# A change to a kernel

A Trainium2 kernel in raw Bass for eight cores. Each change is traced through the code before it is run; then its result is given, and at the end why.

## The inputs

From the reference program:

~~~python
kernel_name = 'mk_xattn_ffn_d1_seqx_r8_41d876'
~~~

The reference program's inputs, by name, type and shape, before any split over the cores:

~~~text
x: float32 [4, 256, 256]
ctx_1024: float32 [4, 256, 128]
L0_xattn_in_proj_w: float32 [256, 128]
L0_xattn_conv_w: float32 [256, 4]
L0_xattn_conv_b: float32 [256]
L0_xattn_x_proj_w: float32 [40, 256]
L0_xattn_dt_proj_w: float32 [256, 8]
L0_xattn_dt_proj_b: float32 [256]
L0_xattn_A_log: float32 [256, 16]
L0_xattn_D: float32 [256]
L0_ffn_wg: float32 [8, 256]
L0_ffn_gate_w: float32 [8, 256, 512]
L0_ffn_up_w: float32 [8, 256, 512]
L0_ffn_down_w: float32 [8, 512, 256]
L0_ffn_shared_gate_w: float32 [256, 512]
L0_ffn_shared_up_w: float32 [256, 512]
L0_ffn_shared_down_w: float32 [512, 256]
~~~

## The kernel

This version passes the check below. Parts that the changes do not touch are left out, as marked.

~~~python
from contextlib import ExitStack
import concourse.bass as bass
from concourse import mybir
F32 = mybir.dt.float32
F32R = mybir.dt.float32r
BF16 = mybir.dt.bfloat16
ALU = mybir.AluOpType
ACT = mybir.ActivationFunctionType
AX_X = mybir.AxisListType.X
P = 128
CORES = 8
B = 4
L = 256
OWN = 128
WIN = 2 * OWN
DM = 128
H = 256
KH = H // P
NS = 16
DR = 8
DC = 4
I = 512
IC = I // P
E = 8
EPS = 1e-5
BC = 2 * NS
R_HIGH, R_DT, R_MID, R_LOW = range(0, P, 2 * NS)
SHARED = E
NG = 4
GROUPS = NS // NG
UNITS = [(k, g) for k in range(KH) for g in range(GROUPS)]
BLOCKS = WIN // P
KINDS = 3
GATE, UP, DOWN = range(KINDS)
TAP_ORDER = [(0, 1), (0, 2), (1, 1), (0, 3), (1, 2), (1, 3)]
MAT = KH * I
EXPERTS = [SHARED] + list(range(E))
STEPS = len(EXPERTS)
RAW = 8
SPLIT = 11
BEFORE = 9
ROUND_AHEAD = 1
SPLIT_AHEAD = 1
assert IC * H == MAT and WIN == L and BLOCKS == 2
def use_order():
    order = []
    for i in range(STEPS + 2):
        if i < STEPS:
            order += [(i, GATE), (i, UP)]
        if i >= 2:
            order.append((i - 2, DOWN))
    return order
ORDER = use_order()
MATS = len(ORDER)
PLACE = {m: n for n, m in enumerate(ORDER)}
ON_VECTOR = {15, 19, 23}
C_CTX = 0
C_INW = C_CTX + DC - 1 + WIN
C_TAPS = C_INW + H
C_CONVB = C_TAPS + KH * DC
C_FIRST = C_CONVB + KH
C_XPW = C_FIRST
C_IDENT = C_XPW + KH * (P + NS)
C_SEL = C_IDENT + P
C_LIVE = C_SEL + NS
C_ALOG = C_LIVE + 1
C_D = C_ALOG + KH * NS
C_RANK = C_D + KH
C_WG = C_RANK + E
C_END = C_WG + KH * E
def build(nc, xz, xo, params, dt_w, weights, out):
    with ExitStack() as stack:
        def sb(name, shape, dt=F32):
            return stack.enter_context(nc.sbuf_tensor(name, shape, dt))
        def sem(name):
            return stack.enter_context(nc.semaphore(name))
        par = sb("par", [P, C_END])
        dtw = sb("dtw", [DR + 1, H])
        xz_sb = sb("xz_sb", [P, KH, H])
        xo_sb = sb("xo_sb", [P, H])
        w_raw = [sb(f"w_raw{i}", [P, MAT]) for i in range(RAW)]
        w_hi = [sb(f"w_hi{i}", [P, MAT], F32R) for i in range(SPLIT)]
        w_lo = [sb(f"w_lo{i}", [P, MAT], F32R) for i in range(SPLIT)]
        ctx = par[:, C_CTX:C_INW]
        in_w = par[:, C_INW:C_TAPS]
        taps = par[:, C_TAPS:C_CONVB].rearrange("p (k j) -> p k j", k=KH)
        conv_b = par[:, C_CONVB:C_FIRST]
        xp_w = par[:, C_XPW:C_IDENT].rearrange("p (k c) -> p k c", k=KH)
        ident = par[:, C_IDENT:C_SEL]
        live = par[:, C_LIVE:C_ALOG]
        a_log = par[:, C_ALOG:C_D]
        d_skip = par[:, C_D:C_RANK]
        rank = par[:, C_RANK:C_WG]
        wg = par[:, C_WG:C_END].rearrange("p (k e) -> p k e", k=KH)
        filler = sb("filler", [P, I], BF16)
        eps = sb("eps", [P, 1])
        sel = sb("sel", [P, NS], BF16)
        live_half = sb("live_half", [P, 1])
# ... lines 99 to 134 left out
        half_scale = sb("half_scale", [P, 1])
        x1 = sb("x1", [P, H])
        xc = sb("xc", [P, H])
        xc_t = sb("xc_t", [P, KH, P])
        xc_hi = sb("xc_hi", [P, KH, P], F32R)
        xc_lo = sb("xc_lo", [P, KH, P], F32R)
        small = sb("small", [P, 7])
        pick = sb("pick", [P, E])
        pick2 = sb("pick2", [P, E])
        both = sb("both", [P, E])
        wts = sb("wts", [P, E + 1])
        def flat(buf, i):
            return buf[:, :, :].rearrange("p n t -> p (n t)")[:, i * I:(i + 1) * I]
        tanh_g = [flat(decay[0], i) for i in range(2)]
        gated = [flat(decay[1], i) for i in range(2)]
        hid = [flat(state[0], i) for i in range(2)]
        hid_hi = [sb(f"hid_hi{i}", [P, IC, P], F32R) for i in range(2)]
        hid_lo = [sb(f"hid_lo{i}", [P, IC, P], F32R) for i in range(2)]
        result = sb("result", [P, H])
        ps_drive = [stack.enter_context(nc.psum_tensor(f"drives{i}", [P, 2 * I], F32)) for i in range(2)]
        bank = [ps_drive[i // 2][:, i % 2 * I:(i % 2 + 1) * I] for i in range(4)]
        bank += [stack.enter_context(nc.psum_tensor(f"bank{i}", [P, I], F32))[:, :] for i in range(4, 8)]
        ps_conv = bank[0:2]
        ps_xdbl = bank[0]
        ps_ut = bank[1].rearrange("p (k b c) -> p k b c", k=KH, b=BLOCKS)
        ps_tanh_z = bank[2][:, 0:H].rearrange("p (k t) -> p k t", k=KH)
        ps_filler = bank[3]
        ps_step = [bank[4 + k][:, 0:BLOCKS * P].rearrange("p (b c) -> p b c", b=BLOCKS) for k in range(KH)]
        ps_c = bank[4]
        ps_gt = bank[5][:, H:]
        ps_y = [bank[5], bank[6]]
        ps_bt = bank[7][:, 0:BLOCKS * NS]
        ps_delta = bank[6:8]
        ps_filler_late = bank[1]
        ps_xct = bank[2:4]
        ps_logits = bank[3][:, 0:E]
        ps_shifted = bank[3][:, 32:32 + E]
        ps_prob = bank[3][:, 64:64 + E]
        ps_rest = bank[3][:, 96:96 + E]
        ps_one1 = bank[3][:, 128:128 + E]
        ps_gate = bank[0:2]
        ps_up = bank[4:6]
        ps_hid = bank[6:8]
        ps_out = bank[2][:, 0:H]
        par_in, par2_in, dtw_in = sem("par_in"), sem("par2_in"), sem("dtw_in")
        xz_in, xo_in = sem("xz_in"), sem("xo_in")
        w_in = [sem(f"w_in{i}") for i in range(RAW)]
        out_stored = sem("out_stored")
        filler_set, eps_set, ones_set, zeros_set = sem("filler_set"), sem("eps_set"), sem("ones_set"), sem("zeros_set")
        sel_done, live_done = sem("sel_done"), sem("live_done")
        a_exp_done, a_neg_done = sem("a_exp_done"), sem("a_neg_done")
        d_half_done, diag_d_done = sem("d_half_done"), sem("diag_d_done")
        xin_done, tap0_done = sem("xin_done"), sem("tap0_done")
        taps_done = [sem(f"taps_done{k}") for k in range(KH)]
        tanh_u_done, u_done = sem("tanh_u_done"), sem("u_done")
        xdbl_done, bt_done, ut_done = sem("xdbl_done"), sem("bt_done"), sem("ut_done")
        dt_rows_done, rows_hi_done, row_rest_done, rows_done = sem("dt_rows_done"), sem("rows_hi_done"), sem("row_rest_done"), sem("rows_done")
        b_t_done, diag_b_done = sem("b_t_done"), sem("diag_b_done")
        dtp_done, abs_done, exp_done, step_w_done, ln_done = sem("dtp_done"), sem("abs_done"), sem("exp_done"), sem("step_w_done"), sem("ln_done")
        q_done, t_done, delta_done, du_done, turned_done = sem("q_done"), sem("t_done"), sem("delta_done"), sem("du_done"), sem("turned_done")
        decay_done, drive_done, scan_done, c_done = sem("decay_done"), sem("drive_done"), sem("scan_done"), sem("c_done")
        part_done, y_done = sem("part_done"), sem("y_done")
        zstats_link, zmv_done, zn_link, z_done = sem("zstats_link"), sem("zmv_done"), sem("zn_link"), sem("z_done")
        vneg_done, shift_done, tanh_z_done, gate2_done = sem("vneg_done"), sem("shift_done"), sem("tanh_z_done"), sem("gate2_done")
        root_done, lnv_done, rstd_done = sem("root_done"), sem("lnv_done"), sem("rstd_done")
        gt_done, gate_t_done = sem("gt_done"), sem("gate_t_done")
        xo_sum_done, gated_y_done, sum0_done, mean_done = sem("xo_sum_done"), sem("gated_y_done"), sem("sum0_done"), sem("mean_done")
        xc_done, xc_stats_done, mv_done, var_done = sem("xc_done"), sem("xc_stats_done"), sem("mv_done"), sem("var_done")
        xct_done, xc_hi_done, xc_lo_done, xc_t_done, x1_done = sem("xct_done"), sem("xc_hi_done"), sem("xc_lo_done"), sem("xc_t_done"), sem("x1_done")
        post_link, half_scale_done = sem("post_link"), sem("half_scale_done")
        logits_done, shifted_done, prob_done = sem("logits_done"), sem("shifted_done"), sem("prob_done")
        route_link = sem("route_link")
        one1_done, sum_done, share_done = sem("one1_done"), sem("sum_done"), sem("share_done")
        w_hi_done, lo_pool, lo_vector, mat_used = sem("w_hi_done"), sem("lo_pool"), sem("lo_vector"), sem("mat_used")
        tanh_done, gated_done, hid_done = sem("tanh_done"), sem("gated_done"), sem("hid_done")
        hidt_done, hid_hi_done, hid_lo_done = sem("hidt_done"), sem("hid_hi_done"), sem("hid_lo_done")
        result_done = sem("result_done")
        def lo_ready(n):
            if n in ON_VECTOR:
                return lo_vector, sum(m in ON_VECTOR for m in range(n + 1))
            return lo_pool, sum(m not in ON_VECTOR for m in range(n + 1))
        block = stack.enter_context(nc.Block())
        @block.sync
        def _(sp):
            sp.dma_start(par[:, 0:C_FIRST], params[:, 0:C_FIRST]).then_inc(par_in, 16)
            sp.dma_start(par[:, C_FIRST:], params[:, C_FIRST:]).then_inc(par2_in, 16)
            sp.dma_start(dtw[:, :], dt_w).then_inc(dtw_in, 16)
            sp.dma_start(xo_sb[:, :], xo).then_inc(xo_in, 16)
            for n, (i, m) in enumerate(ORDER):
                if n >= RAW:
                    sp.wait_ge(*lo_ready(n - RAW))
                sp.dma_start(w_raw[n % RAW][:, :], weights[EXPERTS[i], m]).then_inc(w_in[n % RAW], 16)
            sp.wait_ge(result_done, 1)
            sp.dma_start(out, result[:, :]).then_inc(out_stored, 16)
            sp.wait_ge(out_stored, 16)
        @block.tensor
        def _(pe):
            def keep_warm(count, bank_of=ps_filler, cols=I):
                for _ in range(count):
                    nc.tensor.matmul(bank_of[:, 0:cols], filler[:, 0:P], filler[:, 0:cols], start=True, stop=True)
            pe.wait_ge(filler_set, 1)
            keep_warm(9)
            pe.wait_ge(par_in, 16)
            for k in range(KH):
                nc.tensor.matmul(ps_conv[k][:, 0:DC - 1 + WIN], in_w[:, k * P:(k + 1) * P], ctx,
                                 start=True, stop=True).then_inc(xin_done, 1)
            for k, j in TAP_ORDER:
                pe.wait_ge(taps_done[k], j)
                keep_warm(2, cols=3 * P)
            def turn_u(k):
                for b in range(BLOCKS):
                    mm = nc.tensor.transpose(ps_ut[:, k, b, :], u2[:, k, b * P:(b + 1) * P], ident)
                mm.then_inc(ut_done, 1)
            pe.wait_ge(par2_in, 16)
            for k in range(KH):
                pe.wait_ge(u_done, k + 1)
                mm = nc.tensor.matmul(ps_xdbl[:, 0:WIN], xp_w[:, k, 0:P], u2[:, k, :], start=(k == 0), stop=(k == KH - 1))
                if k == 0:
                    turn_u(0)
            mm.then_inc(xdbl_done, 1)
            for b in range(BLOCKS):
                for k in range(KH):
                    mm = nc.tensor.matmul(ps_bt[:, b * NS:(b + 1) * NS], u2[:, k, b * P:(b + 1) * P], xp_w[:, k, P:P + NS],
                                          start=(b == 0 and k == 0), stop=(k == KH - 1), skip_group_check=True)
            mm.then_inc(bt_done, 1)
            pe.wait_ge(dt_rows_done, 1)
            pe.wait_ge(dtw_in, 16)
            for k in range(KH):
                for b in range(BLOCKS):
                    mm = nc.tensor.matmul(ps_step[k][:, b, :], dt_rows[:, b * P:(b + 1) * P], dtw[:, k * P:(k + 1) * P],
                                          start=(b == 0), stop=True, skip_group_check=True)
                mm.then_inc(dtp_done, 1)
            turn_u(1)
            def turn_delta(k):
                pe.wait_ge(delta_done, k + 1)
                for b in range(BLOCKS):
                    mm = nc.tensor.transpose(ps_delta[k][:, b * P:(b + 1) * P], delta_t[:, k, b, :], ident)
                mm.then_inc(turned_done, 1)
            def drives(u):
                k, g = UNITS[u]
# ... lines 275 to 279 left out
                for half in range(2):
                    to = ps_drive[1 - u % 2][:, half * I:(half + 1) * I].rearrange("p (n b t) -> p n b t", n=some, b=BLOCKS)
                    first = g * NG + half * some
                    for b in range(BLOCKS):
                        mm = nc.tensor.matmul(to[:, :, b, :], du_t[:, k, b, :], diag_b[:, b, first:first + some, :],
                                              start=(b == 0), stop=True, skip_group_check=True)
                mm.then_inc(drive_done, 1)
            def spread_c(u):
                k, g = UNITS[u]
                if u >= 1:
                    pe.wait_ge(part_done, u)
                for n in range(NG):
                    c = g * NG + n
                    mm = nc.tensor.matmul(ps_c[:, n * OWN:(n + 1) * OWN], sel[:, c:c + 1].to_broadcast([P, P]),
                                          rows[:, :], start=(n == 0), stop=True, skip_group_check=True)
                mm.then_inc(c_done, 1)
            def skip(k):
                nc.tensor.matmul(ps_y[k][:, 0:P], u2[:, k, OWN:], diag_d[:, k, :], start=True, stop=False,
                                 skip_group_check=True)
            def add_states(u):
                k, g = UNITS[u]
                pe.wait_ge(part_done, u + 1)
                for n in range(NG):
                    mm = nc.tensor.matmul(ps_y[k][:, 0:P], part[u % 2][:, n, :], ident, start=False,
                                          stop=(g == GROUPS - 1 and n == NG - 1), is_transpose=True, skip_group_check=True)
                mm.then_inc(y_done, 1)
            turn_delta(0)
            pe.wait_ge(rows_done, 1)
# ... lines 308 to 313 left out
            for k in range(KH):
                mm = nc.tensor.transpose(ps_gt[:, k * P:(k + 1) * P], gate2[:, k, :], ident)
            mm.then_inc(gt_done, 1)
            pe.wait_ge(du_done, KH)
            drives(1)
            pe.wait_ge(diag_d_done, 1)
            pe.wait_ge(gate_t_done, 1)
            skip(0)
            for u in range(len(UNITS)):
                if u + 2 < len(UNITS):
                    drives(u + 2)
                if u == GROUPS:
                    pe.wait_ge(decay_done, GROUPS)
                    skip(1)
                add_states(u)
                if u + 1 < len(UNITS):
                    spread_c(u + 1)
            pe.wait_ge(gated_y_done, KH)
            keep_warm(3, ps_filler_late)
            for k in range(KH):
                pe.wait_ge(xc_done, k + 1)
                nc.tensor.transpose(ps_xct[k][:, 0:P], xc[:, k * P:(k + 1) * P], ident).then_inc(xct_done, 1)
            def logits():
                pe.wait_ge(xc_t_done, KH)
                for k in range(KH):
                    mm = nc.tensor.matmul(ps_logits, xc_t[:, k, :], wg[:, k, :], start=(k == 0), stop=(k == KH - 1))
                mm.then_inc(logits_done, 1)
            def project(i, m):
                n = PLACE[i, m]
                s = n % SPLIT
                pe.wait_ge(w_hi_done, n + 1)
                out_bank = (ps_gate if m == GATE else ps_up)[i % 2]
                if i >= 2:
                    pe.wait_ge(*((gated_done, i - 1) if m == GATE else (hid_done, i - 1)))
                elif i == 1 and m == UP:
                    pe.wait_ge(x1_done, 1)
                low_terms = [(xc_lo, w_hi), (xc_hi, w_lo)]
                todo = [(x, w, k) for x, w in [(xc_hi, w_hi)] + (low_terms if n else low_terms[::-1]) for k in range(KH)]
                for t, (x, w, k) in enumerate(todo):
                    if n == 0 and w is w_hi:
                        pe.wait_ge(xc_lo_done if x is xc_lo else xc_hi_done, k + 1)
                    if w is w_lo and k == 0:
                        pe.wait_ge(*lo_ready(n))
                    mm = nc.tensor.matmul(out_bank, x[:, k, :], w[s][:, k * I:(k + 1) * I],
                                          start=(t == 0), stop=(t == len(todo) - 1))
                mm.then_inc(mat_used, 1)
            def turn(i):
                pe.wait_ge(hid_done, i + 1)
                if i >= 2:
                    pe.wait_ge(hid_lo_done, i - 1)
                else:
                    pe.wait_ge(xc_t_done, KH)
                for c in range(IC):
                    mm = nc.tensor.transpose(ps_hid[i % 2][:, c * P:(c + 1) * P], hid[i % 2][:, c * P:(c + 1) * P], ident)
                mm.then_inc(hidt_done, 1)
            def down(i):
                n = PLACE[i, DOWN]
                s = n % SPLIT
                pe.wait_ge(w_hi_done, n + 1)
                pe.wait_ge(hid_hi_done, i + 1)
                low_terms = [(hid_hi, w_lo), (hid_lo, w_hi)]
                todo = [(hid_hi, w_hi)] + (low_terms if i else low_terms[::-1])
                for a, (h, w) in enumerate(todo):
                    if w is w_lo:
                        pe.wait_ge(*lo_ready(n))
                    if h is hid_lo:
                        pe.wait_ge(hid_lo_done, i + 1)
                    for c in range(IC):
                        mm = nc.tensor.matmul(ps_out, h[i % 2][:, c, :], w[s][:, c * H:(c + 1) * H],
                                              start=(i == 0 and a == 0 and c == 0),
                                              stop=(i == STEPS - 1 and a == len(todo) - 1 and c == IC - 1),
                                              skip_group_check=True)
                mm.then_inc(mat_used, 1)
            for i in range(STEPS + 2):
                if i < STEPS:
                    project(i, GATE)
                    if i == 0:
                        logits()
                    project(i, UP)
                if 1 <= i <= STEPS:
                    turn(i - 1)
                if i >= 2:
                    down(i - 2)
        @block.scalar
        def _(act):
            act.dma_start(xz_sb[:, :, :], xz.rearrange("(k p) h -> p k h", p=P)).then_inc(xz_in, 16)
            def split_hi(n):
                act.wait_ge(w_in[n % RAW], 16 * (n // RAW + 1))
                if n >= SPLIT:
                    act.wait_ge(mat_used, n - SPLIT + 1)
                nc.scalar.copy(w_hi[n % SPLIT][:, :], w_raw[n % RAW][:, :]).then_inc(w_hi_done, 1)
            def variance_log(at):
                nc.scalar.activation(lnv[:, at], mv[:, at, 1], ACT.Ln, bias=eps[:, :]).then_inc(lnv_done, 1)
            def inverse_root(at, count):
                act.wait_ge(lnv_done, count)
                nc.scalar.activation(rstd[:, at], lnv[:, at], ACT.Exp, scale=-0.5).then_inc(rstd_done, 1)
            def tables(name):
                act.preload_act_table_set(name)
            tables("natural_log_exp_and_others")
            act.wait_ge(par_in, 16)
            for k in range(KH):
                act.wait_ge(xin_done, k + 1)
                nc.scalar.activation(conv[:, k, :], ps_conv[k][:, 0:WIN], ACT.Identity, bias=conv_b[:, k:k + 1],
                                     scale=taps[:, k, 0:1]).then_inc(tap0_done, 1)
            act.wait_ge(eps_set, 1)
            act.wait_ge(zmv_done, 1)
# ... lines 420 to 439 left out
            def step_size(k):
                act.wait_ge(dtp_done, k + 1)
                nc.scalar.activation(step_abs[:, k, :, :], ps_step[k], ACT.Abs).then_inc(abs_done, 1)
            def step_exp(k):
                act.wait_ge(abs_done, k + 1)
                nc.scalar.activation(step_e[:, k, :, :], step_abs[:, k, :, :], ACT.Exp, scale=-1.0).then_inc(exp_done, 1)
            def step_1e(k):
                act.wait_ge(exp_done, k + 1)
                nc.scalar.activation(step_w[:, k, :, :], step_e[:, k, :, :], ACT.Identity, bias=1.0).then_inc(step_w_done, 1)
            def step_log(k):
                act.wait_ge(exp_done, k + 1)
                nc.scalar.activation(step_ln[:, k, :, :], step_e[:, k, :, :], ACT.Ln, bias=1.0).then_inc(ln_done, 1)
# ... lines 452 to 467 left out
            act.wait_ge(zeros_set, 1)
            act.wait_ge(a_neg_done, 1)
            split = 0
            for u, (k, g) in enumerate(UNITS):
                act.wait_ge(turned_done, k + 1)
                decays(u)
                if u == 0:
                    act.wait_ge(gt_done, 1)
                    nc.scalar.mul(gate_t[:, :], ps_gt, 0.5).then_inc(gate_t_done, 1)
                else:
                    split_hi(split)
                    split += 1
            while split < BEFORE:
                split_hi(split)
                split += 1
            for k in range(KH):
                act.wait_ge(xct_done, k + 1)
                nc.scalar.copy(xc_hi[:, k, :], ps_xct[k][:, 0:P]).then_inc(xc_hi_done, 1)
            act.wait_ge(mv_done, 1)
            variance_log(slice(KH, KH + 1))
            inverse_root(slice(KH, KH + 1), 2)
            tables("exp_and_others")
            act.wait_ge(half_scale_done, 1)
            for i in range(STEPS + 1):
                if i < STEPS:
                    act.wait_ge(mat_used, PLACE[i, GATE] + 1)
                    if i >= 2:
                        act.wait_ge(gated_done, i - 1)
                    nc.scalar.activation(tanh_g[i % 2], ps_gate[i % 2], ACT.Tanh,
                                         scale=half_scale[:, :]).then_inc(tanh_done, 1)
                if i == 0:
                    act.wait_ge(shifted_done, 1)
                    nc.scalar.activation(ps_prob, ps_shifted, ACT.Exp).then_inc(prob_done, 1)
                for late in range(KINDS):
                    if late == 1 and i >= 1:
                        act.wait_ge(hidt_done, i)
                        if i >= 3:
                            act.wait_ge(mat_used, PLACE[i - 3, DOWN] + 1)
                        nc.scalar.copy(hid_hi[(i - 1) % 2][:, :, :],
                                       ps_hid[(i - 1) % 2].rearrange("p (c t) -> p c t", c=IC)).then_inc(hid_hi_done, 1)
                    if split < min(MATS, BEFORE + ROUND_AHEAD + KINDS * i):
                        split_hi(split)
                        split += 1
        @block.gpsimd
        def _(pool):
            nc.gpsimd.memset(filler[:, :], 1.0).then_inc(filler_set, 1)
            nc.gpsimd.memset(eps[:, :], EPS).then_inc(eps_set, 1)
            nc.gpsimd.memset(dt_rows[:, :], 1.0).then_inc(ones_set, 1)
            nc.gpsimd.memset(decay[0][:, :, 0:1], 0.0)
            nc.gpsimd.memset(decay[1][:, :, 0:1], 0.0).then_inc(zeros_set, 1)
            pool.wait_ge(par2_in, 16)
            nc.gpsimd.tensor_copy(sel[:, :], par[:, C_SEL:C_LIVE]).then_inc(sel_done, 1)
            nc.gpsimd.tensor_scalar(live_half[:, :], live, 0.5, None, ALU.mult).then_inc(live_done, 1)
            pool.wait_ge(a_exp_done, 1)
            nc.gpsimd.tensor_scalar(a_neg[:, :], a_neg[:, :], -1.0, None, ALU.mult).then_inc(a_neg_done, 1)
            y, v, c, r = rstd[:, 0:KH], neg_half_v[:, 0:KH], nr[:, 0:KH], root[:, 0:KH]
            pool.wait_ge(vneg_done, 1)
            pool.wait_ge(rstd_done, 1)
            nc.gpsimd.tensor_tensor(c, y, v, ALU.mult).then_inc(zn_link, 1)
            pool.wait_ge(zn_link, 1)
            nc.gpsimd.tensor_tensor(c, c, y, ALU.mult).then_inc(zn_link, 1)
            pool.wait_ge(zn_link, 2)
            nc.gpsimd.tensor_scalar(c, c, 1.5, None, ALU.add).then_inc(zn_link, 1)
            pool.wait_ge(zn_link, 3)
            nc.gpsimd.tensor_tensor(r, c, y, ALU.mult).then_inc(root_done, 1)
            pool.wait_ge(root_done, 1)
            nc.gpsimd.tensor_scalar(half_root[:, :], r, 0.5, None, ALU.mult).then_inc(zn_link, 1)
            pool.wait_ge(zn_link, 4)
            nc.gpsimd.tensor_tensor(shift[:, :], neg_mean[:, :], half_root[:, :], ALU.mult).then_inc(shift_done, 1)
            def b_diagonals(g):
                for b in range(BLOCKS):
                    ins = nc.gpsimd.tensor_tensor(diag_b[:, b, g * NG:(g + 1) * NG, :],
                                                  ident.unsqueeze(1).to_broadcast([P, NG, P]),
                                                  b_t[:, b, g * NG:(g + 1) * NG].unsqueeze(2).to_broadcast([P, NG, P]), ALU.mult)
                ins.then_inc(diag_b_done, 1)
            def split_lo(n):
                pool.wait_ge(w_hi_done, n + 1)
                nc.gpsimd.tensor_tensor(w_lo[n % SPLIT][:, :], w_raw[n % RAW][:, :], w_hi[n % SPLIT][:, :].bitcast(F32),
                                        ALU.subtract).then_inc(lo_pool, 1)
            nc.gpsimd.tensor_scalar(d_half[:, :], d_skip, 0.5, None, ALU.mult).then_inc(d_half_done, 1)
            pool.wait_ge(b_t_done, 1)
            b_diagonals(0)
            b_diagonals(1)
            pool.wait_ge(d_half_done, 1)
            nc.gpsimd.tensor_tensor(diag_d[:, :, :], ident.unsqueeze(1).to_broadcast([P, KH, P]),
                                    d_half[:, :].unsqueeze(2).to_broadcast([P, KH, P]), ALU.mult).then_inc(diag_d_done, 1)
            b_diagonals(2)
            b_diagonals(3)
            for n in range(MATS):
                if n not in ON_VECTOR:
                    split_lo(n)
        @block.vector
        def _(dve):
            links = {}
            def link(ins, chain):
                links[chain.name] = links.get(chain.name, 0) + 1
                ins.then_inc(chain, 1)
                dve.wait_ge(chain, links[chain.name])
            def split_lo(n):
                dve.wait_ge(w_hi_done, n + 1)
                nc.vector.tensor_tensor(w_lo[n % SPLIT][:, :], w_raw[n % RAW][:, :], w_hi[n % SPLIT][:, :].bitcast(F32),
                                        ALU.subtract).then_inc(lo_vector, 1)
            dve.wait_ge(xz_in, 16)
            for k in range(KH):
                ins = nc.vector.bn_stats(stats[:, k, :], xz_sb[:, k, :])
            link(ins, zstats_link)
            for k in range(KH):
                ins = nc.vector.bn_aggr(mv[:, k, :], stats[:, k, :])
            ins.then_inc(zmv_done, 1)
            def norm_terms():
                dve.wait_ge(zmv_done, 1)
                nc.vector.tensor_scalar(neg_mean[:, :], mv[:, 0:KH, 0], -1.0, None, ALU.mult)
                nc.vector.tensor_scalar(neg_half_v[:, 0:KH], mv[:, 0:KH, 1], EPS, -0.5, ALU.add, ALU.mult).then_inc(vneg_done, 1)
            for k, j in TAP_ORDER:
                if j == 1:
                    dve.wait_ge(tap0_done, k + 1)
                else:
                    dve.wait_ge(taps_done[k], j - 1)
                nc.vector.scalar_tensor_tensor(out=conv[:, k, :], in0=ps_conv[k][:, j:j + WIN],
# ... lines 587 to 613 left out
            def step_sum(k):
                dve.wait_ge(exp_done, k + 1)
                nc.vector.scalar_tensor_tensor(out=ps_step[k], in0=ps_step[k], scalar=0.0,
                                               in1=step_e[:, k, :, :], op0=ALU.max, op1=ALU.add).then_inc(q_done, 1)
            def step_rest(k):
                dve.wait_ge(step_w_done, k + 1)
                dve.wait_ge(q_done, k + 1)
                nc.vector.scalar_tensor_tensor(out=ps_step[k], in0=step_w[:, k, :, :], scalar=-1.0,
                                               in1=ps_step[k], op0=ALU.add, op1=ALU.subtract).then_inc(t_done, 1)
            def step_total(k):
                dve.wait_ge(ln_done, k + 1)
                dve.wait_ge(t_done, k + 1)
                nc.vector.tensor_tensor(delta_t[:, k, :, :], step_ln[:, k, :, :], ps_step[k],
                                        ALU.subtract).then_inc(delta_done, 1)
            def step_u(k):
                dve.wait_ge(ut_done, KH)
                dve.wait_ge(delta_done, k + 1)
                nc.vector.scalar_tensor_tensor(out=du_t[:, k, :, :], in0=ps_ut[:, k, :, :], scalar=0.5,
                                               in1=delta_t[:, k, :, :], op0=ALU.mult, op1=ALU.mult).then_inc(du_done, 1)
            def scan(u):
                dve.wait_ge(drive_done, u + 1)
                dve.wait_ge(decay_done, u + 1)
                nc.vector.tensor_tensor_scan(state[u % 2][:, :, :].rearrange("p n t -> p (n t)"),
                                             decay[u % 2][:, :, :].rearrange("p n t -> p (n t)"), ps_drive[1 - u % 2][:, :], 0.0,
                                             ALU.mult, ALU.add).then_inc(scan_done, 1)
            def parts(u):
                dve.wait_ge(c_done, u + 1)
                dve.wait_ge(scan_done, u + 1)
                if u >= 2:
                    dve.wait_ge(y_done, u - 1)
                nc.vector.tensor_tensor(part[u % 2][:, :, :], state[u % 2][:, :, OWN:],
                                        ps_c.rearrange("p (n t) -> p n t", n=NG), ALU.mult).then_inc(part_done, 1)
            def gated_y(k):
                at = slice(k * P, (k + 1) * P)
                dve.wait_ge(y_done, (k + 1) * GROUPS)
                nc.vector.scalar_tensor_tensor(out=ps_y[k][:, 0:P], in0=ps_y[k][:, 0:P], scalar=1.0, in1=gate_t[:, at],
                                               op0=ALU.mult, op1=ALU.mult, accum_out=y_sum[:, k:k + 1]).then_inc(gated_y_done, 1)
# ... lines 651 to 660 left out
            dve.wait_ge(zeros_set, 1)
            for u in range(len(UNITS)):
                scan(u)
                if u == GROUPS + 1:
# ... lines 665 to 670 left out
                    nc.vector.tensor_scalar(sum0[:, :], y_sum[:, 0:1], xo_sum[:, :], None, ALU.add).then_inc(sum0_done, 1)
            gated_y(1)
            dve.wait_ge(gated_y_done, KH)
            dve.wait_ge(sum0_done, 1)
            nc.vector.tensor_scalar(mean[:, :], y_sum[:, 1:2], sum0[:, :], 1.0 / H, ALU.add, ALU.mult).then_inc(mean_done, 1)
            dve.wait_ge(mean_done, 1)
            for k in range(KH):
                at = slice(k * P, (k + 1) * P)
                nc.vector.scalar_tensor_tensor(out=xc[:, at], in0=ps_y[k][:, 0:P], scalar=mean[:, :], in1=xo_sb[:, at],
                                               op0=ALU.subtract, op1=ALU.add).then_inc(xc_done, 1)
            for k in range(KH):
                dve.wait_ge(xc_done, k + 1)
                nc.vector.bn_stats(stats[:, KH + k, :], xc[:, k * P:(k + 1) * P]).then_inc(xc_stats_done, 1)
            dve.wait_ge(xc_stats_done, KH)
            nc.vector.bn_aggr(mv[:, KH, :], stats[:, KH:, :]).then_inc(mv_done, 1)
            for k in range(KH):
                dve.wait_ge(xc_hi_done, k + 1)
                nc.vector.tensor_tensor(xc_lo[:, k, :], ps_xct[k][:, 0:P], xc_hi[:, k, :].bitcast(F32),
                                        ALU.subtract).then_inc(xc_lo_done, 1)
            dve.wait_ge(mv_done, 1)
            nc.vector.tensor_scalar(neg_half_v[:, KH:KH + 1], mv[:, KH, 1:2], EPS, -0.5, ALU.add, ALU.mult).then_inc(var_done, 1)
            for k in range(KH):
                nc.vector.tensor_copy(xc_t[:, k, :], ps_xct[k][:, 0:P]).then_inc(xc_t_done, 1)
            for k in range(KH):
                at = slice(k * P, (k + 1) * P)
                ins = nc.vector.tensor_tensor(x1[:, at], ps_y[k][:, 0:P], xo_sb[:, at], ALU.add)
            ins.then_inc(x1_done, 1)
            y, v, c = rstd[:, KH:], neg_half_v[:, KH:], nr[:, KH:]
            dve.wait_ge(var_done, 1)
            dve.wait_ge(rstd_done, 2)
            link(nc.vector.tensor_scalar(c, y, v, y, ALU.mult, ALU.mult), post_link)
            nc.vector.tensor_scalar(root[:, KH:], c, 1.5, y, ALU.add, ALU.mult).then_inc(root_done, 1)
            dve.wait_ge(root_done, 2)
            nc.vector.tensor_scalar(half_scale[:, :], root[:, KH:], 0.5, None, ALU.mult).then_inc(half_scale_done, 1)
            link(nc.vector.tensor_scalar(wts[:, E:E + 1], root[:, KH:], 0.5, root[:, KH:], ALU.mult, ALU.mult), post_link)
            split = [n for n in range(MATS) if n in ON_VECTOR]
            def route(ins):
                link(ins, route_link)
            def routes():
                dve.wait_ge(logits_done, 1)
                route(nc.vector.tensor_reduce(small[:, 0:1], ps_logits, AX_X, ALU.max))
                nc.vector.tensor_scalar(ps_shifted, ps_logits, small[:, 0:1], root[:, KH:], ALU.subtract,
                                        ALU.mult).then_inc(shifted_done, 1)
                yield
                dve.wait_ge(prob_done, 1)
                route(nc.vector.scalar_tensor_tensor(out=pick[:, :], in0=ps_shifted, scalar=0.0, in1=rank,
                                                     op0=ALU.is_equal, op1=ALU.mult))
                route(nc.vector.tensor_reduce(small[:, 1:2], pick[:, :], AX_X, ALU.max))
                yield
                route(nc.vector.scalar_tensor_tensor(out=ps_rest, in0=rank, scalar=small[:, 1:2], in1=ps_prob,
                                                     op0=ALU.not_equal, op1=ALU.mult))
                route(nc.vector.tensor_reduce(small[:, 2:3], ps_rest, AX_X, ALU.max))
                nc.vector.tensor_scalar(ps_one1, rank, small[:, 1:2], None, ALU.is_equal).then_inc(one1_done, 1)
                nc.vector.tensor_scalar(small[:, 4:5], small[:, 2:3], 1.0, None, ALU.add).then_inc(sum_done, 1)
                route(nc.vector.scalar_tensor_tensor(out=pick2[:, :], in0=ps_rest, scalar=small[:, 2:3], in1=rank,
                                                     op0=ALU.is_equal, op1=ALU.mult))
                dve.wait_ge(sum_done, 1)
                nc.vector.reciprocal(small[:, 5:6], small[:, 4:5]).then_inc(share_done, 1)
                route(nc.vector.tensor_reduce(small[:, 3:4], pick2[:, :], AX_X, ALU.max))
                dve.wait_ge(share_done, 1)
                nc.vector.tensor_scalar(small[:, 6:7], small[:, 5:6], wts[:, E:E + 1], None, ALU.mult).then_inc(share_done, 1)
                dve.wait_ge(one1_done, 1)
                route(nc.vector.scalar_tensor_tensor(out=both[:, :], in0=rank, scalar=small[:, 3:4], in1=ps_one1,
                                                     op0=ALU.is_equal, op1=ALU.max))
                dve.wait_ge(share_done, 2)
                route(nc.vector.scalar_tensor_tensor(out=wts[:, 0:E], in0=both[:, :], scalar=small[:, 6:7], in1=ps_prob,
                                                     op0=ALU.mult, op1=ALU.mult))
            routing = routes()
            next(routing)
            for i in range(STEPS + 1):
                if i < STEPS:
                    dve.wait_ge(tanh_done, i + 1)
                    nc.vector.scalar_tensor_tensor(out=gated[i % 2], in0=tanh_g[i % 2], scalar=1.0, in1=ps_gate[i % 2],
                                                   op0=ALU.add, op1=ALU.mult).then_inc(gated_done, 1)
                    next(routing, None)
                    dve.wait_ge(gated_done, i + 1)
                    dve.wait_ge(mat_used, PLACE[i, UP] + 1)
                    if i >= 2:
                        dve.wait_ge(hidt_done, i - 1)
                    e = EXPERTS[i]
                    nc.vector.scalar_tensor_tensor(out=hid[i % 2], in0=gated[i % 2], scalar=wts[:, e:e + 1],
                                                   in1=ps_up[i % 2], op0=ALU.mult, op1=ALU.mult).then_inc(hid_done, 1)
                if i >= 1:
                    dve.wait_ge(hid_hi_done, i)
                    if i >= 3:
                        dve.wait_ge(mat_used, PLACE[i - 3, DOWN] + 1)
                    nc.vector.tensor_tensor(hid_lo[(i - 1) % 2][:, :, :],
                                            ps_hid[(i - 1) % 2].rearrange("p (c t) -> p c t", c=IC),
                                            hid_hi[(i - 1) % 2][:, :, :].bitcast(F32), ALU.subtract).then_inc(hid_lo_done, 1)
                if i < STEPS:
                    while split and split[0] < BEFORE + SPLIT_AHEAD + KINDS * i:
                        split_lo(split.pop(0))
            dve.wait_ge(x1_done, 1)
            dve.wait_ge(mat_used, MATS)
            nc.vector.tensor_tensor(result[:, :], ps_out, x1[:, :], ALU.add).then_inc(result_done, 1)
def kernel(x, ctx_1024, L0_xattn_in_proj_w, L0_xattn_conv_w, L0_xattn_conv_b, L0_xattn_x_proj_w,
           L0_xattn_dt_proj_w, L0_xattn_dt_proj_b, L0_xattn_A_log, L0_xattn_D, L0_ffn_wg, L0_ffn_gate_w,
           L0_ffn_up_w, L0_ffn_down_w, L0_ffn_shared_gate_w, L0_ffn_shared_up_w, L0_ffn_shared_down_w):
    import numpy as np
    import concourse.bacc as bacc
    from concourse.bass_utils import run_bass_kernel_spmd
    def halves(a):
        a = np.asarray(a).reshape(-1, P, int(np.prod(np.shape(a)[1:], dtype=int)))
        return a.transpose(1, 0, 2).reshape(P, -1)
    xp = np.zeros((H, P + NS), np.float32)
    sel = np.zeros((P, NS), np.float32)
# ... lines 777 to 783 left out
    down = np.concatenate([np.asarray(L0_ffn_down_w), np.asarray(L0_ffn_shared_down_w)[None]])
    weights = np.ascontiguousarray(
        np.stack([np.stack([halves(gate[e]), halves(up[e]), halves(down[e])]) for e in range(E + 1)]))
    dt_w = np.ascontiguousarray(np.concatenate([np.asarray(L0_xattn_dt_proj_w).T, np.asarray(L0_xattn_dt_proj_b)[None]]))
    x, ctx_1024 = np.asarray(x), np.asarray(ctx_1024)
    in_maps = []
    for core in range(CORES):
# ... lines 791 to 796 left out
        params = np.concatenate([
# ... lines 798 to 800 left out
            np.tile(np.arange(E, 0, -1, dtype=np.float32), (P, 1)), halves(np.asarray(L0_ffn_wg).T)], axis=1)
        in_maps.append({
# ... lines 803 to 805 left out
            "dt_w": dt_w,
            "weights": weights,
        })
    nc = bacc.Bacc("TRN2", target_bir_lowering=False, num_devices=CORES)
    args = [nc.dram_tensor(name, a.shape, mybir.dt.from_np(a.dtype), kind="ExternalInput").ap()
            for name, a in in_maps[0].items()]
    args.append(nc.dram_tensor("out", (OWN, H), F32, kind="ExternalOutput").ap())
    build(nc, *args)
    result = run_bass_kernel_spmd(nc, in_maps, core_ids=list(range(CORES)))
    return np.concatenate([result.results[core]["out"] for core in range(CORES)]).reshape(B, L, H)
~~~

## The check

Each version is built for the chip and then run in the instruction-level simulator with its race detector on. The run must end, and the outputs must be finite and agree with the reference within bounds. A version can fail by a data race, a semaphore race, a deadlock, NaN or inf, wrong values, a read of memory that it has not written, or a refusal by the build. The simulator fills memory that was never written with NaN and refuses most reads of bytes that still belong to an earlier tile.

## Change 1, to the kernel above

~~~diff
--- before.py
+++ after.py
@@ -37,8 +37,8 @@
 EXPERTS = [SHARED] + list(range(E))
 STEPS = len(EXPERTS)
 RAW = 8
-SPLIT = 11
-BEFORE = 9
+SPLIT = 9
+BEFORE = 8
 ROUND_AHEAD = 1
 SPLIT_AHEAD = 1
 assert IC * H == MAT and WIN == L and BLOCKS == 2
@@ -53,7 +53,10 @@
 ORDER = use_order()
 MATS = len(ORDER)
 PLACE = {m: n for n, m in enumerate(ORDER)}
-ON_VECTOR = {15, 19, 23}
+WHOLE = [n for n, (i, _) in enumerate(ORDER) if i == 0]
+SPLITS = [n for n in range(MATS) if n not in WHOLE]
+TURN = {n: j for j, n in enumerate(SPLITS)}
+ON_VECTOR = {12, 16, 20}
 C_CTX = 0
 C_INW = C_CTX + DC - 1 + WIN
 C_TAPS = C_INW + H
@@ -79,6 +82,7 @@
         xz_sb = sb("xz_sb", [P, KH, H])
         xo_sb = sb("xo_sb", [P, H])
         w_raw = [sb(f"w_raw{i}", [P, MAT]) for i in range(RAW)]
+        w_whole = [sb(f"w_whole{m}", [P, MAT]) for m in range(KINDS)]
         w_hi = [sb(f"w_hi{i}", [P, MAT], F32R) for i in range(SPLIT)]
         w_lo = [sb(f"w_lo{i}", [P, MAT], F32R) for i in range(SPLIT)]
         ctx = par[:, C_CTX:C_INW]
@@ -148,6 +152,7 @@
         tanh_g = [flat(decay[0], i) for i in range(2)]
         gated = [flat(decay[1], i) for i in range(2)]
         hid = [flat(state[0], i) for i in range(2)]
+        hid_t = sb("hid_t", [P, IC, P])
         hid_hi = [sb(f"hid_hi{i}", [P, IC, P], F32R) for i in range(2)]
         hid_lo = [sb(f"hid_lo{i}", [P, IC, P], F32R) for i in range(2)]
         result = sb("result", [P, H])
@@ -179,6 +184,7 @@
         par_in, par2_in, dtw_in = sem("par_in"), sem("par2_in"), sem("dtw_in")
         xz_in, xo_in = sem("xz_in"), sem("xo_in")
         w_in = [sem(f"w_in{i}") for i in range(RAW)]
+        whole_in = [sem(f"whole_in{m}") for m in range(KINDS)]
         out_stored = sem("out_stored")
         filler_set, eps_set, ones_set, zeros_set = sem("filler_set"), sem("eps_set"), sem("ones_set"), sem("zeros_set")
         sel_done, live_done = sem("sel_done"), sem("live_done")
@@ -207,12 +213,12 @@
         one1_done, sum_done, share_done = sem("one1_done"), sem("sum_done"), sem("share_done")
         w_hi_done, lo_pool, lo_vector, mat_used = sem("w_hi_done"), sem("lo_pool"), sem("lo_vector"), sem("mat_used")
         tanh_done, gated_done, hid_done = sem("tanh_done"), sem("gated_done"), sem("hid_done")
-        hidt_done, hid_hi_done, hid_lo_done = sem("hidt_done"), sem("hid_hi_done"), sem("hid_lo_done")
+        hidt_done, hid_t_done, hid_hi_done, hid_lo_done = sem("hidt_done"), sem("hid_t_done"), sem("hid_hi_done"), sem("hid_lo_done")
         result_done = sem("result_done")
-        def lo_ready(n):
-            if n in ON_VECTOR:
-                return lo_vector, sum(m in ON_VECTOR for m in range(n + 1))
-            return lo_pool, sum(m not in ON_VECTOR for m in range(n + 1))
+        def lo_ready(j):
+            if j in ON_VECTOR:
+                return lo_vector, sum(m in ON_VECTOR for m in range(j + 1))
+            return lo_pool, sum(m not in ON_VECTOR for m in range(j + 1))
         block = stack.enter_context(nc.Block())
         @block.sync
         def _(sp):
@@ -221,9 +227,13 @@
             sp.dma_start(dtw[:, :], dt_w).then_inc(dtw_in, 16)
             sp.dma_start(xo_sb[:, :], xo).then_inc(xo_in, 16)
             for n, (i, m) in enumerate(ORDER):
-                if n >= RAW:
-                    sp.wait_ge(*lo_ready(n - RAW))
-                sp.dma_start(w_raw[n % RAW][:, :], weights[EXPERTS[i], m]).then_inc(w_in[n % RAW], 16)
+                if i == 0:
+                    sp.dma_start(w_whole[m][:, :], weights[EXPERTS[i], m]).then_inc(whole_in[m], 16)
+                    continue
+                j = TURN[n]
+                if j >= RAW:
+                    sp.wait_ge(*lo_ready(j - RAW))
+                sp.dma_start(w_raw[j % RAW][:, :], weights[EXPERTS[i], m]).then_inc(w_in[j % RAW], 16)
             sp.wait_ge(result_done, 1)
             sp.dma_start(out, result[:, :]).then_inc(out_stored, 16)
             sp.wait_ge(out_stored, 16)
@@ -338,61 +348,78 @@
                 for k in range(KH):
                     mm = nc.tensor.matmul(ps_logits, xc_t[:, k, :], wg[:, k, :], start=(k == 0), stop=(k == KH - 1))
                 mm.then_inc(logits_done, 1)
+            def project_whole(m):
+                pe.wait_ge(whole_in[m], 16)
+                for k in range(KH):
+                    pe.wait_ge(xc_t_done, k + 1)
+                    mm = nc.tensor.matmul((ps_gate if m == GATE else ps_up)[0], xc_t[:, k, :], w_whole[m][:, k * I:(k + 1) * I],
+                                          start=(k == 0), stop=(k == KH - 1))
+                mm.then_inc(mat_used, 1)
             def project(i, m):
-                n = PLACE[i, m]
-                s = n % SPLIT
-                pe.wait_ge(w_hi_done, n + 1)
+                j = TURN[PLACE[i, m]]
+                s = j % SPLIT
+                pe.wait_ge(w_hi_done, j + 1)
                 out_bank = (ps_gate if m == GATE else ps_up)[i % 2]
                 if i >= 2:
                     pe.wait_ge(*((gated_done, i - 1) if m == GATE else (hid_done, i - 1)))
                 elif i == 1 and m == UP:
                     pe.wait_ge(x1_done, 1)
-                low_terms = [(xc_lo, w_hi), (xc_hi, w_lo)]
-                todo = [(x, w, k) for x, w in [(xc_hi, w_hi)] + (low_terms if n else low_terms[::-1]) for k in range(KH)]
+                todo = [(x, w, k) for x, w in [(xc_hi, w_hi), (xc_lo, w_hi), (xc_hi, w_lo)] for k in range(KH)]
                 for t, (x, w, k) in enumerate(todo):
-                    if n == 0 and w is w_hi:
+                    if i == 1 and m == GATE and w is w_hi:
                         pe.wait_ge(xc_lo_done if x is xc_lo else xc_hi_done, k + 1)
                     if w is w_lo and k == 0:
-                        pe.wait_ge(*lo_ready(n))
+                        pe.wait_ge(*lo_ready(j))
                     mm = nc.tensor.matmul(out_bank, x[:, k, :], w[s][:, k * I:(k + 1) * I],
                                           start=(t == 0), stop=(t == len(todo) - 1))
                 mm.then_inc(mat_used, 1)
             def turn(i):
                 pe.wait_ge(hid_done, i + 1)
-                if i >= 2:
-                    pe.wait_ge(hid_lo_done, i - 1)
+                if i >= 3:
+                    pe.wait_ge(hid_lo_done, i - 2)
+                elif i == 2:
+                    pe.wait_ge(hid_t_done, 1)
                 else:
                     pe.wait_ge(xc_t_done, KH)
                 for c in range(IC):
                     mm = nc.tensor.transpose(ps_hid[i % 2][:, c * P:(c + 1) * P], hid[i % 2][:, c * P:(c + 1) * P], ident)
                 mm.then_inc(hidt_done, 1)
+            def down_whole():
+                pe.wait_ge(whole_in[DOWN], 16)
+                pe.wait_ge(hid_t_done, 1)
+                for c in range(IC):
+                    mm = nc.tensor.matmul(ps_out, hid_t[:, c, :], w_whole[DOWN][:, c * H:(c + 1) * H],
+                                          start=(c == 0), stop=False, skip_group_check=True)
+                mm.then_inc(mat_used, 1)
             def down(i):
-                n = PLACE[i, DOWN]
-                s = n % SPLIT
-                pe.wait_ge(w_hi_done, n + 1)
-                pe.wait_ge(hid_hi_done, i + 1)
-                low_terms = [(hid_hi, w_lo), (hid_lo, w_hi)]
-                todo = [(hid_hi, w_hi)] + (low_terms if i else low_terms[::-1])
+                j = TURN[PLACE[i, DOWN]]
+                s = j % SPLIT
+                pe.wait_ge(w_hi_done, j + 1)
+                pe.wait_ge(hid_hi_done, i)
+                todo = [(hid_hi, w_hi), (hid_hi, w_lo), (hid_lo, w_hi)]
                 for a, (h, w) in enumerate(todo):
                     if w is w_lo:
-                        pe.wait_ge(*lo_ready(n))
+                        pe.wait_ge(*lo_ready(j))
                     if h is hid_lo:
-                        pe.wait_ge(hid_lo_done, i + 1)
+                        pe.wait_ge(hid_lo_done, i)
                     for c in range(IC):
-                        mm = nc.tensor.matmul(ps_out, h[i % 2][:, c, :], w[s][:, c * H:(c + 1) * H],
-                                              start=(i == 0 and a == 0 and c == 0),
+                        mm = nc.tensor.matmul(ps_out, h[i % 2][:, c, :], w[s][:, c * H:(c + 1) * H], start=False,
                                               stop=(i == STEPS - 1 and a == len(todo) - 1 and c == IC - 1),
                                               skip_group_check=True)
                 mm.then_inc(mat_used, 1)
-            for i in range(STEPS + 2):
+            project_whole(GATE)
+            project_whole(UP)
+            pe.wait_ge(xc_lo_done, KH)
+            logits()
+            for i in range(1, STEPS + 2):
                 if i < STEPS:
                     project(i, GATE)
-                    if i == 0:
-                        logits()
                     project(i, UP)
-                if 1 <= i <= STEPS:
+                if i <= STEPS:
                     turn(i - 1)
-                if i >= 2:
+                if i == 2:
+                    down_whole()
+                elif i > 2:
                     down(i - 2)
         @block.scalar
         def _(act):
@@ -400,7 +427,7 @@
             def split_hi(n):
                 act.wait_ge(w_in[n % RAW], 16 * (n // RAW + 1))
                 if n >= SPLIT:
-                    act.wait_ge(mat_used, n - SPLIT + 1)
+                    act.wait_ge(mat_used, SPLITS[n - SPLIT] + 1)
                 nc.scalar.copy(w_hi[n % SPLIT][:, :], w_raw[n % RAW][:, :]).then_inc(w_hi_done, 1)
             def variance_log(at):
                 nc.scalar.activation(lnv[:, at], mv[:, at, 1], ACT.Ln, bias=eps[:, :]).then_inc(lnv_done, 1)
@@ -481,7 +508,7 @@
                 split_hi(split)
                 split += 1
             for k in range(KH):
-                act.wait_ge(xct_done, k + 1)
+                act.wait_ge(xc_t_done, k + 1)
                 nc.scalar.copy(xc_hi[:, k, :], ps_xct[k][:, 0:P]).then_inc(xc_hi_done, 1)
             act.wait_ge(mv_done, 1)
             variance_log(slice(KH, KH + 1))
@@ -501,11 +528,12 @@
                 for late in range(KINDS):
                     if late == 1 and i >= 1:
                         act.wait_ge(hidt_done, i)
-                        if i >= 3:
+                        if i >= 4:
                             act.wait_ge(mat_used, PLACE[i - 3, DOWN] + 1)
-                        nc.scalar.copy(hid_hi[(i - 1) % 2][:, :, :],
-                                       ps_hid[(i - 1) % 2].rearrange("p (c t) -> p c t", c=IC)).then_inc(hid_hi_done, 1)
-                    if split < min(MATS, BEFORE + ROUND_AHEAD + KINDS * i):
+                        to, ready = (hid_t, hid_t_done) if i == 1 else (hid_hi[(i - 1) % 2], hid_hi_done)
+                        nc.scalar.copy(to[:, :, :],
+                                       ps_hid[(i - 1) % 2].rearrange("p (c t) -> p c t", c=IC)).then_inc(ready, 1)
+                    if split < min(len(SPLITS), BEFORE + ROUND_AHEAD + KINDS * i):
                         split_hi(split)
                         split += 1
         @block.gpsimd
@@ -553,9 +581,9 @@
                                     d_half[:, :].unsqueeze(2).to_broadcast([P, KH, P]), ALU.mult).then_inc(diag_d_done, 1)
             b_diagonals(2)
             b_diagonals(3)
-            for n in range(MATS):
-                if n not in ON_VECTOR:
-                    split_lo(n)
+            for j in range(len(SPLITS)):
+                if j not in ON_VECTOR:
+                    split_lo(j)
         @block.vector
         def _(dve):
             links = {}
@@ -684,13 +712,14 @@
             dve.wait_ge(xc_stats_done, KH)
             nc.vector.bn_aggr(mv[:, KH, :], stats[:, KH:, :]).then_inc(mv_done, 1)
             for k in range(KH):
+                dve.wait_ge(xct_done, k + 1)
+                nc.vector.tensor_copy(xc_t[:, k, :], ps_xct[k][:, 0:P]).then_inc(xc_t_done, 1)
+            for k in range(KH):
                 dve.wait_ge(xc_hi_done, k + 1)
                 nc.vector.tensor_tensor(xc_lo[:, k, :], ps_xct[k][:, 0:P], xc_hi[:, k, :].bitcast(F32),
                                         ALU.subtract).then_inc(xc_lo_done, 1)
             dve.wait_ge(mv_done, 1)
             nc.vector.tensor_scalar(neg_half_v[:, KH:KH + 1], mv[:, KH, 1:2], EPS, -0.5, ALU.add, ALU.mult).then_inc(var_done, 1)
-            for k in range(KH):
-                nc.vector.tensor_copy(xc_t[:, k, :], ps_xct[k][:, 0:P]).then_inc(xc_t_done, 1)
             for k in range(KH):
                 at = slice(k * P, (k + 1) * P)
                 ins = nc.vector.tensor_tensor(x1[:, at], ps_y[k][:, 0:P], xo_sb[:, at], ALU.add)
@@ -703,7 +732,7 @@
             dve.wait_ge(root_done, 2)
             nc.vector.tensor_scalar(half_scale[:, :], root[:, KH:], 0.5, None, ALU.mult).then_inc(half_scale_done, 1)
             link(nc.vector.tensor_scalar(wts[:, E:E + 1], root[:, KH:], 0.5, root[:, KH:], ALU.mult, ALU.mult), post_link)
-            split = [n for n in range(MATS) if n in ON_VECTOR]
+            split = sorted(ON_VECTOR)
             def route(ins):
                 link(ins, route_link)
             def routes():
@@ -750,9 +779,9 @@
                     e = EXPERTS[i]
                     nc.vector.scalar_tensor_tensor(out=hid[i % 2], in0=gated[i % 2], scalar=wts[:, e:e + 1],
                                                    in1=ps_up[i % 2], op0=ALU.mult, op1=ALU.mult).then_inc(hid_done, 1)
-                if i >= 1:
-                    dve.wait_ge(hid_hi_done, i)
-                    if i >= 3:
+                if i >= 2:
+                    dve.wait_ge(hid_hi_done, i - 1)
+                    if i >= 4:
                         dve.wait_ge(mat_used, PLACE[i - 3, DOWN] + 1)
                     nc.vector.tensor_tensor(hid_lo[(i - 1) % 2][:, :, :],
                                             ps_hid[(i - 1) % 2].rearrange("p (c t) -> p c t", c=IC),
~~~

### Trace

1. The diff in order.
- Constants: SPLIT 11→9, BEFORE 9→8, new WHOLE, SPLITS, TURN; ON_VECTOR {12,16,20}, now counted in j.
- New SBUF `w_whole` ×3 and `hid_t`; new semaphores `whole_in` ×3 and `hid_t_done`.
- SP: step 0 (the shared expert) goes to `w_whole`, the others to `w_raw[j % 8]`.
- PE: `project_whole`, `down_whole`; `project`, `turn`, `down` re-indexed; logits now after both whole projections.
- Act: `split_hi` waits `SPLITS[n - SPLIT] + 1`; xc_hi waits xc_t_done; the first hidden copy goes to `hid_t`.
- Pool: loop over 24 splits.
- DVE: xc_t copies moved before xc_lo; `hid_lo` starts at i=2.

2. Numbers. ORDER has 27 entries: places 0,1 = step 0 G,U; 2,3 = step 1; then place 3i-2 = (i,G), 3i-1 = (i,U), 3i = (i-2,D); 25 = (7,D), 26 = (8,D). WHOLE = [0,1,6]. SPLITS = 2,3,4,5,7,…,26, 24 entries. TURN gives 2→0, 5→3, 7→4, 26→23.
PE increments mat_used in this order: whole G (1), whole U (2), 1G, 1U, 2G, 2U (6), down_whole (7), 3G (8), 3U, down(1) (10). This matches PLACE+1, and ends at 3+24 = 27 = MATS.

3. Space. MAT is 1024 fp32, 4096 bytes. Before: 8+11+11 = 30 buffers; after: 8+3+9+9 = 29. `hid_t` adds 512×4 = 2048 bytes. The net change is 2 KiB less. Four more semaphores join roughly a hundred, against the 256 on the core, of which some are reserved.

4. Do raw slots get reloaded too early? `sp.wait_ge(*lo_ready(j - RAW))`: j=8 waits lo_pool 1; j=20 waits lo_ready(12) = lo_vector 1; j=23 waits lo_ready(15), on Pool. Each lo waited `w_hi_done, n + 1`, so both readers of the slot have finished. The w_in wait for j=8 is 16*(8//8+1) = 32, and the earlier 16 was observed before that reload. No two loads are in flight on one w_in.

5. Are `w_hi` and `w_lo` slots free? split_hi(9) waits mat_used SPLITS[0]+1 = 3, project(1,GATE), slot 0. split_hi(13) waits SPLITS[4]+1 = 8, project(3,GATE), slot 4. split_hi(23) waits SPLITS[14]+1 = 18, slot 5. The lo writers wait w_hi_done j+1, which follows that wait. Slot 3 passes from Pool (j=3) to DVE (j=12) to Pool (j=21): split_hi(21) waits mat_used SPLITS[12]+1 = 16, and down(3) waited lo_vector 1. Closed.

6. Could Act hang? Before the post-norm part it does splits 0..6 in the unit loop and 7 after it; none needs mat_used or a second raw load. At i=0 it does split 8: w_in[0] ≥ 32 needs lo 0, which Pool does. At i≥1 the splits are 3i+6, 3i+7, 3i+8.
- i=1: 9 needs mat_used 3; then hidt_done 1 (turn(0), after project(1,UP)); 10 needs 4; 11 needs 5, project(2,GATE), which wants gated_done 1, made at DVE i=0.
- i=2: 12 needs 6; then hidt_done 2; 13 needs 8. PE passes down_whole on hid_t_done 1 (Act i=1), then project(3,GATE) on gated_done 2 (DVE i=1). 14 needs 9, project(3,UP), on hid_done 2.
- i=3: 15 needs 10, down(1). That wants turn(2) issued (hid_done 3, DVE i=2), hid_hi_done 1 (Act i=2) and hid_lo_done 1 (DVE i=2). All precede.
- i=5: 21 needs 16, down(3): hid_lo_done 3 comes at DVE i=4 and lo_vector 1 at DVE i=2.

7. Could DVE hang on its splits? Limit 9+3i: 12 at i=2, 16 at i=3, 20 at i=4. split_lo(16) needs w_hi_done 17, Act i=3 late 1, which needs mat_used SPLITS[7]+1 = 11, project(4,GATE), on gated_done 3 from DVE i=2. split_lo(20) needs split_hi(20), hence mat_used 15, project(5,UP), on hid_done 4 from DVE i=3; down(2) before it wants hid_hi_done 2 and hid_lo_done 2, both of i=3. No cycle.

8. The moved xc_t copies. DVE waits xct_done k+1, copies, and increments xc_t_done. Act waits `xc_t_done, k + 1`, then reads ps_xct[k]; DVE xc_lo waits xc_hi_done k+1. The Trainium skill's PSUM rules make two engines reading one bank together an error. Bank 2 goes DVE, Act, DVE; bank 3 likewise. When Act reads bank 2, DVE is at most copying from bank 3. Act's dropped xct_done wait is contained in xc_t_done. DVE reaches the copies without waiting on Act's xc_hi, so there is no circle.

9. Logits write `bank[3][:, 0:E]`, over ps_xct[1]. Formerly xc_t_done KH came after xc_lo in DVE order and guarded this; now xc_t comes earlier. Do logits clobber data that xc_lo still needs? `pe.wait_ge(xc_lo_done, KH)` stands directly before `logits()`, and xc_lo follows xc_hi. Both readers are done. That same wait covers bank 2 before down_whole starts ps_out.

10. Banks of the whole projections. GATE writes bank 0, last read by scan(7); xc_t_done and gated_y_done come after it on DVE. UP writes bank 4, whose ps_c reads ended before the last add_states (part_done 8). x1 reads banks 5 and 6: project(1,UP) in bank 5 waits x1_done, and turn(0) in bank 6 follows that wait on PE. project(1,GATE) writes bank 1, where only the earlier fillers were. project(2,GATE) and (2,UP) wait gated_done 1 and hid_done 1 for banks 0 and 4.

11. Hidden indices. hid_hi_done and hid_lo_done now count from expert step 1, so index i has count i: `down(i)` waits i for both. turn(2) reuses bank 6, whose only reader for index 0 is the hid_t copy; it waits hid_t_done 1. turn(3) waits hid_lo_done 1, index 1, bank 7. turn(8) waits 6.
Buffer reuse: at i=3 index 2 takes hid_hi[0], unused so far; at i=4 index 3 takes hid_hi[1] after PLACE[1,DOWN]+1 = 10. DVE does the same for hid_lo, and waits hid_hi_done i-1 before reading the bank.

12. Operands. `xc_t`, `hid_t` and `w_whole` are all fp32. Outputs are 512 and 256 fp32 columns, at most one 2 KiB bank. hid_t has one writer, Act i=1, before its only read. down_whole has start at c=0 and down(1..8) start=False over the same 256 columns, so the sum is kept. The Trainium skill says such a first matmul clears the bank's bits; no other group uses bank 2 then.

13. Values. For step 0 the exact fp32 product replaces the three-term split over the same unscaled xc, and half_scale and wts apply as before. The unprinted parts of decays and drives are not changed by the diff.

14. Weighing. No fault was found. The riskiest new access is the logits write over ps_xct[1] now that xc_t_done comes early, closed by `pe.wait_ge(xc_lo_done, KH)`. Next is the slot and count arithmetic, which traced clean. The forecast is a pass.

Verdict before the run: it passes the check (chance of passing: 92 in 100).

### Result

The version passed the check. It also gave the right result on a Trainium2 chip.

## Why change 1 passed

A near version failed with a data race:

~~~text
PsumBankConflict: PSUM bank conflict (core 0): PE WRITE(drives1) and the earlier Activation READ(drives1) both use PSUM bank 3, partitions 0-31, and nothing orders them: the earlier instruction is Activation instruction #64 and engine PE is only synchronized with Activation instructions through #60.
Prior Instruction I-778 : ACT TensorCopy wait:S[xc_t_done]>=2 out=[dt.float32r@xc_hi_set+128:[[256, 128], [1, 128]]] in=[dt.float32@drives1_set+512:[[1024, 128], [1, 128]]]  update:S[xc_hi_done]++1
[cut]
~~~

From that version to this one:

~~~diff
--- before.py
+++ after.py
@@ -409,6 +409,7 @@
                 mm.then_inc(mat_used, 1)
             project_whole(GATE)
+            project_whole(UP)
+            pe.wait_ge(xc_lo_done, KH)
             logits()
-            project_whole(UP)
             for i in range(1, STEPS + 2):
                 if i < STEPS:
~~~

The riskiest place is PSUM bank 3, which holds both `ps_xct[1]` (`ps_xct = bank[2:4]`) and `ps_logits = bank[3][:, 0:E]`. Before the change, Act's read and the `xc_lo` reads of bank 3 were ordered before `logits()` twice over: `project(0, GATE)`, ahead of it on PE, had waited for `xc_lo_done` at 2, a wait that `project_whole(GATE)` does not have, and `pe.wait_ge(xc_t_done, KH)` was enough by itself. The `xc_t` copies stood after the `xc_lo` subtractions on DVE, and each of those had waited for `xc_hi_done`. The change moves the copies ahead of both, so `xc_t_done` at 2 no longer shows that Act has read bank 3; Act's own read starts on that same count.

The near version shows this. There `logits()` followed `project_whole(GATE)` with no further wait. PE and Act instruction I-778 (`wait:S[xc_t_done]>=2`, updating `xc_hi_done`) were both released by the same count, and the message reports the PE write and the Activation read on bank 3 with "nothing orders them". The later DVE read for `xc_lo` was equally open by the code, though the message does not name it.

In this version `pe.wait_ge(xc_lo_done, KH)` stands directly before `logits()`. A count of 2 means both subtractions are done, hence both Act copies too. Moving `project_whole(UP)` forward orders nothing here, since it waits only for its weights and for `xc_t_done`, and writes bank 4. The deciding rule is in the message and in the Trainium skill's page on PSUM: accesses by two engines to one bank must be ordered, even at different columns. The near version on a chip: not run.

The trace in hindsight. Step 9 decided it: it asked whether logits overwrite what `xc_lo` still needs, and closed that with `pe.wait_ge(xc_lo_done, KH)`, the line the near version lacked. One statement is false. Step 10 says of bank 1 "where only the earlier fillers were"; `ps_drive[0]` spans banks 0 and 1, so drives(7) also wrote it and scan(7) read it. DVE order before `gated_y_done`, which PE awaits, closes that read. The other counts hold on recount: mat_used ends at 27, split_hi(21) waits 16, split_lo(16) needs mat_used 11, and space shrinks by 2048 bytes. The simulator pass settles the deadlock doubts of steps 6 and 7 in the simulator; the chip result was right as well. Step 13 sets the unprinted parts aside, and the finding does not rest on them.

To carry over. When a semaphore's producer is moved earlier on its engine, check every waiter that relied on the instructions formerly ahead of it, above all a matmul that writes the same PSUM bank at other columns or under another name.
